# A change to a kernel

A Trainium2 kernel in raw Bass. Each change is traced through the code before it is run; then its result is given, and at the end why.

## The inputs

From the reference program:

~~~python
kernel_name = 'mk_gnn_resnorm_d2_gnn_r8_4d85a6'
~~~

The reference program's inputs, by name, type and shape:

~~~text
x: float32 [6250, 128]
src: int32 [200000]
dst: int32 [200000]
L0_gnn_W: float32 [128, 128]
L0_gnn_att: float32 [1, 4, 64]
L1_gnn_linA_w: float32 [3, 128, 256]
L1_gnn_linA_b: float32 [3, 128]
L1_gnn_linB_w: float32 [3, 1, 128]
L1_gnn_linB_b: float32 [3, 1]
L1_gnn_lin_w: float32 [3, 128, 256]
L1_gnn_lin_b: float32 [3, 128]
L1_gnn_gamma: float32 [2, 128]
L1_gnn_beta: float32 [2, 128]
L1_gnn_final_w: float32 [128, 128]
L1_gnn_final_b: float32 [128]
~~~

## The kernel

This version passes the check below. Parts that the changes do not touch are left out, as marked.

~~~python
from contextlib import ExitStack, contextmanager
import numpy as np
import concourse.bass as bass
from concourse import mybir
F32 = mybir.dt.float32
I32 = mybir.dt.int32
BF16 = mybir.dt.bfloat16
ALU = mybir.AluOpType
ACT = mybir.ActivationFunctionType
P = 128
T = 4
GE = P * T
# ... lines 13 to 23 stand in the diff
CH = 250
LOOKAHEAD = 4
SLOPE = 0.2
EPS = 1e-5
BIG = 1e30
C_LP, C_A2, C_A1, C_LH, C_B, C_AB = (P * n for n in range(6))
C_BB, C_LB, C_GA, C_BE = (P * 6 + n for n in range(4))
PW = P * 6 + 4
# ... lines 32 to 38 stand in the diff
PREP_IDX = PREP_MORE + 2 * T + 1
def reached(k0, off, n, done=None):
    if done is not None and not done["ahead"]:
        return False
    return not isinstance(k0, int) or k0 + off >= n
def node_steps(eng, turns, order, per=BU):
    def step(turn, off, new=True):
        for lag, stage in order:
            if reached(turn * per, off, lag) and (new or off < lag):
                stage(turn, off - lag)
    for turn in range(2):
        for off in range(per):
            step(turn, off)
    with eng.Fori(2, turns) as turn:
        for off in range(per):
            step(turn, off)
    for off in range(max(lag for lag, stage in order)):
        step(turns, off, new=False)
class Window:
    def __init__(self, g, node, n, w, q, k):
        self.g, self.node, self.n, self.w, self.q, self.k = g, node, n, w, q, k
def gnn_kernel(nc, x, src, dst, W0, att, linA_w, linA_b, linB_w, linB_b, lin_w, lin_b, gamma, beta, final_w, final_b,
               out):
    N, D = x.shape
    E = src.shape[0]
    L = linA_w.shape[0]
    NBLK = 50
    NP = NB * NBLK
    NF = N // NB
    NR = N - NF * NB
    RS = NR // 16 * 16
    assert D == P and N % (CH * BU) == 0 and NP >= N + W and (NF, NR) == (48, 106)
    CQ = 4
# ... lines 72 to 79 stand in the diff
    assert REST == U - 1
    assert NG % U == 0 and QP <= P and L * 4 * D + D <= U * T * 2 * D - NBLK * D
    QW = GE * CQ
    QF = E // QW
    QS = QF // 16 * 16
    QC = E - QF * QW
    NT = NBLK // BU
    TB = 3
# ... lines 88 to 91 left out
    TW = 2 * D
    NPAIR = NBLK // 2
    QB = 4
    FS = 4
# ... lines 96 to 99 left out
    NEM = -(-N // EMC)
    assert TW == 2 * D and 2 * TW == LHC == 512 and N % CH == 0
    NA = NP
    AC = max(NA, NBLK * TW // 2)
    C = D // H
    NW = 4 + 3 * L - 2
# ... lines 106 to 111 stand in the diff
    T1 = nc.dram_tensor("mp_rows", (NP, TW), F32, kind="Internal").ap()
    REL = nc.dram_tensor("rel_dst", (NG, GE), F32, kind="Internal").ap()
    REL16 = nc.dram_tensor("rel_dst16", (NG, GE), BF16, kind="Internal").ap()
    MORE = nc.dram_tensor("more_windows", (1, NG), I32, kind="Internal").ap()
    BASE = nc.dram_tensor("window_base", (1, NG), I32, kind="Internal").ap()
    with ExitStack() as ctx:
        def sb(name, shape, dt=F32):
            return ctx.enter_context(nc.sbuf_tensor(name, shape, dt))
        def sem(name):
            return ctx.enter_context(nc.semaphore(name))
        PS = [ctx.enter_context(nc.psum_tensor(f"ps{n}", [P, 512], F32)) for n in range(8)]
        xT = sb("xT", [P, NP])
        mh = sb("mh", [P, NA])
        acc = sb("acc", [P, 2, AC])
# ... lines 126 to 134 left out
        base_sb = per_group[0:1, :]
# ... lines 136 to 141 left out
        baseF = sb("baseF", [P, CQ])
        baseI = sb("baseI", [P, CQ], I32)
        moreF = sb("moreF", [P, CQ])
        moreI = sb("moreI", [P, 2, CQ], I32)
        G = sb("G", [P, U, T * TW])
        Grows = G[:, :, :].rearrange("p u (t c) -> p u t c", t=T)
        rel16 = G[0:QP, 0, 0:QW // 2].bitcast(BF16)
        ring = sb("ring", [P, 8, GE])
        relbc = ring[:, 0, :]
        relbc16 = ring[:, 0:4, :].bitcast(BF16).rearrange("p a (b e) -> p (a b) e", b=2)
        selT = ring[:, 4:8, :]
        pen = sb("pen", [P, 2, GE])
# ... lines 154 to 159 stand in the diff
        weighted = sb("weighted", [P, 4, T * D])
        R = weighted[:, 0:2, :]
        ex4 = sb("ex4", [P, 2, T * H])
        mx = sb("mx", [P, 4, 2])
        sm = sb("sm", [P, 4, S, 2])
        sm16 = sb("sm16", [P, 4, S - 1, 2], BF16)
        rhs16 = sb("rhs16", [P, 2, S, 2 * H], BF16)
        dg = sb("dg", [P, 2, S, W], BF16)
        e8 = sb("e8", [P, 2, T, 2 * H])
        den4 = sb("den4", [H, 2, W])
        al = sb("al", [P, 2, 4, T * H])
        mnew = sb("mnew", [P, 2, W])
        dd = sb("dd", [P, 4, 2 * W])
        ee = sb("ee", [P, 4, 2 * W])
        tt = sb("tt", [P, 2, 2, 2 * W])
# ... lines 175 to 182 stand in the diff
        awinP = [PS[4 + b][0:W, 0:D] for b in range(2)]
        flat = ring[:, :, :].rearrange("p a b -> p (a b)")
        def room(lo, width):
            return flat[:, lo:lo + BU * width].rearrange("p (u c) -> p u c", u=BU)
        tbl = flat[:, 0:4 * TB * TW].rearrange("p (u b c) -> p u b c", u=4, b=TB)
        xcols = flat[:, 4 * TB * TW:4 * TB * TW + 2 * TB * NB].rearrange("p (u n) -> p u n", u=2)
# ... lines 189 to 226 left out
        ident = sb("ident", [P, P])
# ... lines 228 to 253 left out
        rel_stored = sem("rel_stored")
# ... lines 255 to 262 left out
        t0_ps = sem("t0_ps")
        tbl_act = sem("tbl_act")
        tbl_dve = sem("tbl_dve")
# ... lines 266 to 277 stand in the diff
                    "ee R nd tt acc").split()}
        gat_sems["al"] = [sem(f"gat_al{n}") for n in range(4)]
        mp_sems = {name: sem(f"mp_{name}") for name in (
                    "selT sel hwin win awin hk hidden part logit gate selw agg acc").split()}
# ... lines 282 to 318 stand in the diff
        x_idx = sem("x_idx")
        x_rows = sem("x_rows")
        x_win = sem("x_win")
        x_shift = sem("x_shift")
# ... lines 323 to 329 stand in the diff
        ln_numT = sem("ln_numT")
        ln_den = sem("ln_den")
        ln_rden = sem("ln_rden")
# ... lines 333 to 363 left out
        def nodes(turn, off, per=BU):
# ... lines 365 to 377 left out
        def node(b):
# ... lines 379 to 409 left out
        def extra_windows(eng, q):
            before = windows_before(eng, q)
            total = windows_before(eng, 1)
            with eng.If(total > 0):
                eng.wait_ge(x_counted, 1)
                eng.sem_inc(waited, 1)
                with eng.Fori(0, NG) as g:
                    count = eng.value_load(more[0:1, bass.ds(g, 1)], min_val=0, max_val=N // W)
                    earlier = eng.value_load(first[0:1, bass.ds(g, 1)], min_val=0, max_val=MAXW)
                    base = eng.value_load(base_sb[0:1, bass.ds(g, 1)], min_val=0, max_val=N - 1)
# ... lines 420 to 426 left out
        def _(sp):
# ... lines 428 to 446 left out
            def store_table(j):
                lo, n = TB * j, len(triple(j))
# ... lines 449 to 475 left out
            def load_params():
                with nc.allow_non_contiguous_dma(reason="columns of small weights"):
                    sp.dma_start(fbcol[:, :], col(final_b)).then_inc(weights_loaded, 16)
                    sp.dma_start(params[:, :, C_B:C_B + D],
                                 linB_w.rearrange("l o k -> (o l) k").partition_broadcast(P)).then_inc(weights_loaded, 16)
                    sp.dma_start(params[:, :, C_AB:C_AB + D], linA_b.partition_broadcast(P)).then_inc(weights_loaded, 16)
                    sp.dma_start(params[:, :, C_BB:C_BB + 1], linB_b.partition_broadcast(P)).then_inc(weights_loaded, 16)
# ... lines 483 to 486 left out
                            sp.dma_start(params[:, l, C_BE:C_BE + 1], col(beta[l, :])).then_inc(weights_loaded, 16)
            sp.wait_ge(counts_loaded, 32)
            sp.wait_ge(rel_stored, 32)
# ... lines 490 to 499 stand in the diff
            def gat_offsets(k0, off):
                if reached(k0, off, U):
# ... lines 502 to 517 stand in the diff
                gat_body(turn * U)
            gat_body(LAST, REST)
# ... lines 520 to 528 stand in the diff
                    sp.wait_ge(ln_y, n + (off - BU + 1))
                rows = NB if n + off < NF else RS
                if n + off == NF:
                    sp.dma_start(xrows[RS:NR, u, :], x[NF * NB + RS:N, :]).then_inc(x_tail, 16)
                    sp.wait_ge(x_tail, 48)
                first = min(n + off, NF) * NB
                sp.dma_start(xrows[0:rows, u, :], x[first:first + rows, :]).then_inc(x_in[u], 16)
            sp.wait_ge(gat["acc"], GR)
            for b in range(NBLK):
                load_x(b // BL, b % BL)
            for l in range(L):
                kl = l * GR
                km = kl + windows_before(sp, l)
                for q in range(NQ):
                    lo, n = QB * q, len(blocks(q))
                    sp.wait_ge(l_rows, l * NPAIR + (lo + n) // 2)
                    sp.dma_start(T1[lo * NB:(lo + n) * NB, :].rearrange("(b n) c -> n b c", n=NB),
                                 rows_all[:, lo * TW:(lo + n) * TW].rearrange("n (b c) -> n b c", c=TW)).then_inc(t1_out, 16)
                def offsets(k0, off):
# ... lines 548 to 565 left out
            for u in range(NQ):
                lo, n, k = QB * u, len(final_blocks(u)), u % FS
# ... lines 568 to 577 left out
        def _(pool):
# ... lines 579 to 590 left out
            def gather(table, to, tiles, off, before, freed):
                u = off % U
                if freed is not None:
                    pool.wait_ge(freed[0], freed[1])
                pool.wait_ge(idx_ready, before + off + 1)
                pool.sem_inc(waited, 1)
                for t in range(tiles):
                    pool.indirect_dma_start(
                        out=to[:, t, :], out_offset=None, in_=table,
                        in_offset=bass.IndirectOffsetOnAxis(ap=idx[:, T * u + t:T * u + t + 1], axis=0),
                    ).then_inc(gathered[u], 16)
# ... lines 602 to 621 left out
            def ln_residual(turn, off):
# ... lines 623 to 625 left out
                nc.gpsimd.tensor_tensor(grows[0:NB, u, :], grows[0:NB, u, :], xrows[0:NB, u, :],
                    ALU.add).then_inc(ln_y, 1)
            node_steps(pool, NT // 2, ((5, ln_residual),), BL)
            for l in range(L):
                kl = l * GR
# ... lines 631 to 639 stand in the diff
                    for off in range(V):
                        layer_gather(turn * V, off)
                for off in range(REST):
                    layer_gather(LAST, off)
                with extra_windows(pool, l + 1) as at:
                    gather_extra(T1, at)
        @block.scalar
        def _(act):
            for n in range(BU):
                lo, hi = n * NT, min((n + 1) * NT, NF)
# ... lines 650 to 653 left out
            act.dma_start(xall[RS:NR, NF, :], x[NF * NB + RS:N, :]).then_inc(x_tail, 16)
            act.wait_ge(weightsT_ps, 1)
            nc.scalar.copy(WT[:, :], PS[0][:, 0:D]).then_inc(weightsT_kept, 1)
# ... lines 657 to 662 left out
            def table_rows(j):
# ... lines 664 to 668 left out
                nc.scalar.copy(tbl[:, j % 4, 0:n, 0:D], out_bank(j)[:, :, 0:D]).then_inc(tbl_act, 1)
                nc.scalar.copy(si_all[:, TB * j:TB * j + n, :], out_bank(j)[:, :, D + H:TO]).then_inc(tbl_act, 1)
            table_x(0)
            act.wait_ge(wa_ps, 1)
            nc.scalar.copy(rhs0[:, D:TO], PS[0][:, 2 * D:2 * D + 2 * H]).then_inc(weightsT_kept, 1)
# ... lines 674 to 678 left out
            def copy_idx(k0, off):
                nc.scalar.copy(idx[:, T * (off % U):T * (off % U) + T],
                               idx_all[:, bass.ds(k0 * T + off * T, T)]).then_inc(idx_ready, 1)
            act.wait_ge(prep, PREP_IDX)
            for off in range(LOOKAHEAD):
                copy_idx(0, off)
            for l in range(L):
                act.wait_ge(weightsT_ps, l + 2)
# ... lines 687 to 692 stand in the diff
                act.wait_ge(done["selT"], k0 + (off + 1))
                nc.scalar.activation(pen[:, off % 2, :], selT16[:, off % 4, :], ACT.Identity, bias=negbig[:, 0:1],
                                     scale=BIG).then_inc(done["pen"], 1)
            def gat_den4(k0, off, done=gat):
                if reached(k0, off, 2, done):
                    act.wait_ge(done["nd"], k0 + (off - 1))
                act.wait_ge(done["den"], k0 + (off + 1))
                nc.scalar.copy(den4[:, off % 2, :], PS[4 + off % 2][0:H, 2 * W:3 * W]).then_inc(done["den4"], 1)
            def gat_exp(k0, off, done=gat):
                act.wait_ge(done["dd"], 2 * k0 + (2 * off + 2))
                nc.scalar.activation(ee[:, off % 4, :], dd[:, off % 4, :], ACT.Exp).then_inc(done["ee"], 1)
                if reached(k0, off, 2, done):
                    act.wait_ge(done["den"], k0 + (off - 1))
                    act.wait_ge(done["R"], k0 + (off - 1))
                act.wait_ge(done["al"][3], k0 + (off + 1))
                nc.scalar.activation(PS[6 + off % 2][:, :].rearrange("p (s c) -> p s c", c=C),
                                     al[:, off % 2, 3, :].unsqueeze(2).to_broadcast([P, T * H, C]),
                                     ACT.Exp).then_inc(done["ex"], 1)
                nc.scalar.activation(ex4[:, off % 2, :], al[:, off % 2, 3, :], ACT.Exp).then_inc(done["ex4"], 1)
# ... lines 712 to 723 stand in the diff
                if off < stop:
                    gat_pen(k0, off)
                if reached(k0, off, 2) and off - 2 < stop:
                    gat_exp(k0, off - 2)
                if reached(k0, off, 3) and off - 3 < stop:
                    gat_den4(k0, off - 3)
            for off in range(U):
                gat_step(0, off)
            with act.Fori(1, NG // U - 1) as turn:
# ... lines 733 to 737 left out
            def copy_idx_extra(at):
                act.wait_ge(x_free, at.w + (at.q + 1))
                nc.scalar.copy(xidx[:, :], idx_all[:, bass.ds(at.g * T, T)]).then_inc(x_idx, 1)
            with extra_windows(act, 0) as at:
                copy_idx_extra(at)
                for stage in (gat_pen, gat_exp, gat_den4):
                    stage(GR + at.n, 0, one_by_one(gat_sems, at.w))
            def ln_block(turn, off):
# ... lines 746 to 748 left out
                nc.scalar.copy(gblk[:, off % BU, :, :], acc[:, :, nodes(turn, off, BL)]).then_inc(ln_blk, 1)
# ... lines 750 to 756 left out
            def ln_to_x1(turn, off):
                act.wait_ge(ln_x1T, turn * BL + (off + 1))
                nc.scalar.activation(xT[:, nodes(turn, off, BL)], PS[spare(off)][:, 0:NB], ACT.Identity,
                                     bias=fbcol[:, 0:1]).then_inc(ln_x1, 1)
            def ln_to_h(turn, off):
                nc.scalar.copy(hT[:, nodes(turn, off, BL)], PS[spare(off)][:, 0:NB]).then_inc(ln_h, 1)
# ... lines 763 to 769 stand in the diff
                for off in range(U - LOOKAHEAD):
                    idx_ahead(l + 1, 0, off, U)
                act.wait_ge(t1_out, 16 * NQ * (l + 1))
                for c in range(NLH):
                    at = lh_nodes(c)
                    act.wait_ge(l_lh_ps, l * NLH + c + 1)
                    nc.scalar.copy(acc[:, 0, at], lh_bank(c)[:, 0:at.stop - at.start]).then_inc(l_init, 1)
                def keep_window(k0, off, done=mp):
                    if reached(k0, off, 4, done):
                        act.wait_ge(done["hk"], km + k0 + (off - 3))
                    act.wait_ge(done["win"], km + k0 + (off + 1))
                    nc.scalar.copy(awin[:, off % 4, :], awinP[off % 2]).then_inc(done["awin"], 1)
                def gate_of(k0, off, done=mp):
# ... lines 783 to 828 stand in the diff
                with act.Fori(1, BODIES) as turn:
# ... lines 830 to 836 stand in the diff
                        stage(GR + at.n, 0, one_by_one(mp_sems, at.w))
                act.wait_ge(mp["acc"], km + GR)
                act.sem_inc(waited, 1)
# ... lines 840 to 854 left out
            def f_scale(u):
# ... lines 856 to 858 left out
                for n, b in enumerate(final_blocks(u)):
                    rows = final_rows(b)
# ... lines 861 to 869 left out
        def _(dve):
            v = nc.vector
            done = [0]
            def then(ins):
                done[0] += 1
                ins.then_inc(prep, 1)
                dve.wait_ge(prep, done[0])
# ... lines 877 to 900 left out
            then(v.tensor_scalar(dh[:, :], iotaF[:, 0:H], pF[:, 2:3], None, ALU.is_equal))
            then(v.tensor_scalar(dn[:, :], iotaF[:, 0:W], pF[:, 1:2], None, ALU.is_equal))
            assert done[0] == PREP_CONST
            dve.wait_ge(dst_loaded, 48)
            then(v.tensor_copy(dstF, dstI))
            dst_g = dstF.rearrange("q (c e) -> q c e", c=CQ)
# ... lines 907 to 912 stand in the diff
            then(v.tensor_single_scalar(rel16.rearrange("q (c t p) -> q c p t", c=CQ, t=T),
                                        relF.rearrange("q (c p t) -> q c p t", c=CQ, t=T), NONE16, ALU.min))
            assert done[0] == PREP_REL16
            dve.wait_ge(src_loaded, 48)
            then(v.tensor_copy(srcF, srcI))
            assert done[0] == PREP_SRC
# ... lines 919 to 951 left out
            base, held = {}, {}
# ... lines 953 to 966 left out
            def gat_selT(k0, off, done=gat):
                if reached(k0, off, 4, done):
                    dve.wait_ge(done["e8"], k0 + (off - 3))
                    dve.wait_ge(done["pen"], k0 + (off - 3))
                dve.wait_ge(*done["offsets"](0, k0, off))
# ... lines 972 to 976 left out
            def gat_mx(k0, off, done=gat):
# ... lines 978 to 980 left out
                dve.wait_ge(done["sjT"], k0 + (off + 1))
                dve.wait_ge(done["pen"], k0 + (off + 1))
                if reached(k0, off, 1, done):
                    dve.wait_ge(done["mx"], k0 + off)
                dve.sem_inc(waited, 1)
# ... lines 986 to 998 stand in the diff
                dve.wait_ge(done["ma"], k0 + (off + 1))
                v.tensor_copy(sm16[:, off % 4, 0, :], sm[:, off % 4, 0, :]).then_inc(done["hi"], 1)
            def gat_r1(k0, off, done=gat):
                dve.wait_ge(done["hi"], k0 + (off + 1))
                v.tensor_tensor(sm[:, off % 4, 1, :], sm[:, off % 4, 0, :], sm16[:, off % 4, 0, :],
                                ALU.subtract).then_inc(done["r1"], 1)
            def gat_mid(k0, off, done=gat):
                dve.wait_ge(done["r1"], k0 + (off + 1))
                v.tensor_copy(sm16[:, off % 4, 1, :], sm[:, off % 4, 1, :]).then_inc(done["mid"], 1)
            def gat_r2(k0, off, done=gat):
                dve.wait_ge(done["mid"], k0 + (off + 1))
                v.tensor_tensor(sm[:, off % 4, 2, :], sm[:, off % 4, 1, :], sm16[:, off % 4, 1, :],
                                ALU.subtract).then_inc(done["r2"], 1)
            def gat_rhs(k0, off, done=gat):
                if reached(k0, off, 2, done):
                    dve.wait_ge(done["e8"], k0 + (off - 1))
                dve.wait_ge(done["r2"], k0 + (off + 1))
# ... lines 1016 to 1074 left out
            def gat_tt(k0, off, done=gat):
# ... lines 1076 to 1081 left out
                if reached(k0, off, 1, done):
                    dve.wait_ge(done["acc"], k0 + off)
# ... lines 1084 to 1087 left out
            def gat_acc(k0, off, done=gat):
                t2 = tt[:, off % 2, :, :].rearrange("p a (s n) -> p a s n", s=2)
                dve.wait_ge(done["tt"], 2 * k0 + (2 * off + 2))
                v.tensor_tensor(held["run"], t2[:, 0, :, :], t2[:, 1, :, :], ALU.add).then_inc(done["acc"], 1)
# ... lines 1092 to 1095 left out
            def gat_step(k0, off, stop=U):
                for lag, stage in gat_order:
                    if reached(k0, off, lag) and off - lag < stop:
                        stage(k0, off - lag)
            dve.wait_ge(prep, PREP_IDX + 3)
# ... lines 1101 to 1106 stand in the diff
            with dve.Fori(1, NG // U - 1) as turn:
                k0 = turn * U
                load_bases(k0, -U, U)
                for off in range(U):
                    gat_step(k0, off)
            load_bases(LAST, -U, U)
            for off in range(REST + 5):
                gat_step(LAST, off, REST)
            def make_extra_sel(at, tile, rows, node, selT_done, sel_done, window):
# ... lines 1116 to 1120 left out
                dve.wait_ge(*window)
                v.tensor_scalar(tile[0:rows, 0, :].rearrange("n (t p) -> n p t", t=T),
                                relbc[0:rows, :].rearrange("n (p t) -> n p t", t=T),
                                shift[0:rows, 0:1], node, ALU.subtract, ALU.is_equal).then_inc(selT_done, 1)
# ... lines 1125 to 1211 left out
            for l in range(L):
                kl = l * GR
                km = kl + windows_before(dve, l)
# ... lines 1215 to 1248 left out
                def mp_hwin(k0, off, done=mp):
                    if reached(k0, off, 4, done):
                        dve.wait_ge(done["win"], km + k0 + (off - 3))
                    v.tensor_copy(hwin[:, off % 4, :], hT[:, bass.ds(base[off], W)]).then_inc(done["hwin"], 1)
                def mp_selT(k0, off, done=mp):
                    if reached(k0, off, 4, done):
                        dve.wait_ge(done["hk"], km + k0 + (off - 3))
                    dve.wait_ge(*done["offsets"](l + 1, k0, off))
                    v.tensor_tensor(selT[0:W, off % 4, :], relbc16[0:W, off % U, :],
                                    nodeP[0:W, :].to_broadcast([W, GE]), ALU.is_equal).then_inc(done["selT"], 1)
                def mp_sel(k0, off, done=mp):
                    rel4 = rel_all[:, bass.ds(k0 * T + off * T, T)].unsqueeze(2).to_broadcast([P, T, W])
                    v.tensor_tensor(selP[:, off % 4, :].rearrange("p (t n) -> p t n", t=T),
# ... lines 1262 to 1275 stand in the diff
                    if reached(k0, off, 4, done):
                        dve.wait_ge(done["gate"], km + k0 + (off - 3))
                    dve.wait_ge(done["hidden"], km + k0 + (off + 1))
                    for t in range(T):
                        v.scalar_tensor_tensor(junk[:, P * t:P * t + P], pen[:, off % 2, P * t:P * t + P], 0.0,
# ... lines 1281 to 1283 left out
                def mp_C(k0, off, done=mp):
                    dve.wait_ge(done["gate"], km + k0 + (off + 1))
                    one = selP[:, off % 4, :] if done["ahead"] else sel[:, 0, :]
                    v.tensor_tensor(selw[:, off % 4, :].rearrange("p (t n) -> p t n", t=T),
                                    one.rearrange("p (t n) -> p t n", t=T),
                                    gate[:, off % 4, :].unsqueeze(2).to_broadcast([P, T, W]),
                                    ALU.mult).then_inc(done["selw"], 1)
# ... lines 1291 to 1295 left out
                    v.tensor_tensor(run, run, PS[2 + off % 2][:, 0:W], ALU.add).then_inc(done["acc"], 1)
                mp_order = ((1, mp_hidden), (4, mp_E), (0, mp_selT), (1, mp_logit), (2, mp_C), (0, mp_sel))
                def step(k0, off, stop=U):
                    if stop == V or off + 1 < stop:
                        mp_hwin(k0, off + 1)
                    for lag, stage in mp_order:
                        if reached(k0, off, lag) and off - lag < stop:
                            stage(k0, off - lag)
# ... lines 1304 to 1363 left out
        def _(pe):
            mm, tr = nc.tensor.matmul, nc.tensor.transpose
# ... lines 1366 to 1399 left out
            mm(PS[0][:, 2 * D:2 * D + 2 * H], WT[:, :], ablk[:, :], start=True, stop=True).then_inc(wa_ps, 1)
# ... lines 1401 to 1410 left out
                tbl_kept(pe, j)
            for l in range(L):
                for n, c in enumerate((3 * D, D, 0, 2 * D)):
# ... lines 1414 to 1426 stand in the diff
            def gat_e8(k0, off, done=gat):
                b = off % 2
                if reached(k0, off, 2, done):
                    pe.wait_ge(done["mkept"], k0 + (off - 1))
                    pe.wait_ge(done["e8s"], k0 + (off - 1))
                pe.wait_ge(done["selT"], k0 + (off + 1))
# ... lines 1433 to 1436 left out
                pe.wait_ge(done["dg"], k0 + (off + 1))
                for s in range(S):
                    i = mm(PS[2 + b][:, P:P + W], headrep[:, :], dg[:, b, s, :], start=(s == 0), stop=(s == S - 1))
                i.then_inc(done["e8"], 1)
            def gat_den(k0, off, done=gat):
# ... lines 1442 to 1444 left out
                pe.wait_ge(done["sel"], k0 + (off + 1))
                pe.wait_ge(done["ex4"], k0 + (off + 1))
# ... lines 1447 to 1449 left out
                i.then_inc(done["den"], 1)
            def gat_nd(k0, off, done=gat):
                b = off % 2
                pe.wait_ge(done["den4"], k0 + (off + 1))
                mm(PS[4 + b][:, W:2 * W], rep4[:, :], den4[:, b, :], start=True, stop=True)
                pe.wait_ge(done["R"], k0 + (off + 1))
                for t in range(T):
                    i = mm(PS[4 + b][:, 0:W], R[:, b, D * t:D * t + D], sel[:, off % U, W * t:W * t + W],
                           start=(t == 0), stop=(t == T - 1))
                i.then_inc(done["nd"], 1)
            def gat_step(k0, off, stop=U):
                for lag, stage in ((0, gat_sjT), (3, gat_den), (4, gat_nd), (1, gat_e8)):
                    if reached(k0, off, lag) and off - lag < stop:
                        stage(k0, off - lag)
            for off in range(U):
                gat_step(0, off)
            with pe.Fori(1, NG // U - 1) as turn:
                k0 = turn * U
                for off in range(U):
                    gat_step(k0, off)
            for off in range(REST + 4):
                gat_step(LAST, off, REST)
            with extra_windows(pe, 0) as at:
                for stage in (gat_sjT, gat_e8, gat_den, gat_nd):
                    stage(GR + at.n, 0, one_by_one(gat_sems, at.w))
            def ln_turn(turn, off):
# ... lines 1476 to 1480 left out
                mm(PS[u][0:NB, P:P + H], gblk[:, u, 1, :], dsel[:, :], start=True, stop=True).then_inc(ln_numT, 1)
# ... lines 1482 to 1491 left out
            for l in range(L):
                kl = l * GR
                km = kl + windows_before(pe, l)
# ... lines 1495 to 1521 left out
                def mp_win(k0, off, done=mp):
                    if reached(k0, off, 2, done):
                        pe.wait_ge(done["awin"], km + k0 + (off - 1))
                    pe.wait_ge(done["hwin"], km + k0 + (off + 1))
                    mm(awinP[off % 2], hwin[:, off % 4, :], w[:, C_A1:C_A1 + D], start=True,
                       stop=True).then_inc(done["win"], 1)
                def mp_hk(k0, off, done=mp):
                    if reached(k0, off, 2, done):
                        pe.wait_ge(done["hidden"], km + k0 + (off - 1))
                    pe.wait_ge(done["awin"], km + k0 + (off + 1))
                    pe.wait_ge(done["selT"], km + k0 + (off + 1))
                    for t in range(T):
                        i = mm(PS[off % 2][:, D * t:D * t + D], selT[0:W, off % 4, P * t:P * t + P],
                               awin[:, off % 4, :], start=True, stop=True)
                    i.then_inc(done["hk"], 1)
                def mp_agg(k0, off, done=mp):
                    if reached(k0, off, 2, done):
# ... lines 1539 to 1545 stand in the diff
                    if stop == V or off + 1 < stop:
                        mp_win(k0, off + 1)
                    if reached(k0, off, 3) and off - 3 < stop:
                        mp_agg(k0, off - 3)
                    if off < stop:
                        mp_hk(k0, off)
# ... lines 1552 to 1559 left out
                with extra_windows(pe, l + 1) as at:
                    for stage in (mp_win, mp_hk, mp_agg):
                        stage(GR + at.n, 0, one_by_one(mp_sems, at.w))
# ... lines 1563 to 1588 left out
~~~

## The check

Each version is built for the chip and then run in the instruction-level simulator with its race detector on. The run must end, and the outputs must be finite and agree with the reference within bounds. A version can fail by a data race, a semaphore race, a deadlock, NaN or inf, wrong values, a read of memory that it has not written, or a refusal by the build. The simulator fills memory that was never written with NaN and refuses most reads of bytes that still belong to an earlier tile.

## Change 1, to the kernel above

~~~diff
--- before.py
+++ after.py
@@ -13,11 +13,9 @@
 W = 32
 S = 3
 H = 4
+AL = 8
 U = 8
 V = 4 * U
-ROWS = 8
-FAR = {19: 0}
-NEAR = {3: 1}
 NB = 128
 BU = 5
 BL = 2 * BU
@@ -32,7 +30,7 @@
 PREP_IDENT = 3
 PREP_ABLK = PREP_IDENT + 6
 PREP_CONST = PREP_ABLK + 13
-PREP_REL = PREP_CONST + 5
+PREP_REL = PREP_CONST + 7
 PREP_REL16 = PREP_REL + 1
 PREP_SRC = PREP_REL16 + 1
 PREP_MORE = PREP_SRC + 5
@@ -72,8 +70,7 @@
     QP = -(-E // (GE * CQ))
     NG = QP * CQ
     BODIES = NG // V
-    LANES = len(FAR) + len(NEAR)
-    assert NG == BODIES * V + U and V == 2 * P // ROWS and (BODIES * V + max(NEAR) + 1) * GE <= E
+    assert NG == BODIES * V + U
     GR = -(-E // GE)
     LAST = NG - U
     REST = GR - LAST
@@ -106,6 +103,10 @@
     IW = N // W + 2
     MAXW = (L + 1) * NG * (N // W)
     PADDST = 16 * N
+    PH = W // AL
+    NW8 = -(-N // W)
+    BASEMASK = (1 << (N - 1).bit_length()) - AL
+    assert P == W * H and 2 * NW8 <= 512 and P < NW8 <= 2 * P and NW8 * W <= NP and (NW8 + 1) * P <= NA * H
     NONE16 = 255.0
     T0 = nc.dram_tensor("gat_rows", (NP, TW), F32, kind="Internal").ap()
     SI = nc.dram_tensor("gat_si", (NA * H, 1), F32, kind="Internal").ap()
@@ -154,6 +155,9 @@
         sel = sb("sel", [P, U, T * W])
         selw = sb("selw", [P, 4, T * W])
         selT16 = selT.bitcast(BF16)[:, :, 0:GE]
+        sirows = selT[:, :, GE // 2:GE].rearrange("p c (b r) -> p c b r", b=2)
+        siw = xT[:, 0:NW8 * W].rearrange("p (a c e) -> p c a e", c=PH, e=AL)[:, :, :, 0]
+        siP = [PS[6 + k][:, 0:2 * NW8].rearrange("p (c a) -> p c a", c=2) for k in range(2)]
         hwin = sb("hwin", [P, 4, W])
         awin = sb("awin", [W, 4, D])
         junk = sb("junk", [P, GE])
@@ -175,8 +179,6 @@
         logit = sb("logit", [P, 4, T])
         wP = PS[6][:, 0:D]
         gate = sb("gate", [P, 4, T])
-        lone = acc[:, 1, 0:LANES * T * TW].rearrange("p (k t c) -> p k t c", k=LANES, t=T)
-        lone_ids = acc[0:1, 1, LANES * T * TW:LANES * (T * TW + P)].bitcast(I32)
         selP = PS[7][:, :].rearrange("p (b c) -> p b c", b=4)
         iotaP = PS[6][:, 2 * D:2 * D + W]
         nodeP = PS[6][:, 3 * D:3 * D + 1]
@@ -266,12 +268,12 @@
         tbl_out = [sem(f"tbl_out{n}") for n in range(4)]
         t1_out = sem("t1_out")
         si_out = sem("si_out")
+        si_in = sem("si_in")
+        siw_ps = sem("siw_ps")
+        siw_kept = sem("siw_kept")
         idx_ready = sem("idx_ready")
         waited = sem("waited")
         gathered = [sem(f"gathered{n}") for n in range(U)]
-        rows_in = [[sem(f"rows_in{n}_{m}") for m in range(2)] for n in range(LANES)]
-        act_ids_in = sem("act_ids_in")
-        win_in = [sem(f"win_in{n}") for n in range(4)]
         offs_in = [sem(f"offs_in{n}") for n in range(2)]
         gat_sems = {name: sem(f"gat_{name}") for name in (
                     "selT sel pen sjT mx dg mxs ma hi r1 mid r2 e8s den den4 rhs e8 mnew dd mkept ex ex4 "
@@ -282,37 +284,10 @@
         def rows_landed(stage, k0, off):
             whole = 64 * (NG // U - (off % U == U - 1))
             return gathered[off % U], 8 * k0 + (stage * whole + 64 * (off // U + 1))
-        def window_landed(stage, k0, off):
-            whole = 16 * (NG // 4 - (off % 4 == 3))
-            return win_in[off % 4], 4 * k0 + (stage * whole + 16 * (off // 4 + 1))
         def offsets_landed(stage, k0, off):
             return offs_in[off // 4 % 2], 2 * k0 + (stage * 2 * NG + 16 * (off // U + 1))
-        def lane(k0, off):
-            if off % V in FAR:
-                return FAR[off % V]
-            return NEAR.get(off % V) if not (isinstance(k0, int) and k0 == 0) else None
-        def slot(k0, off):
-            return Grows[:, off % U, :, :] if lane(k0, off) is None else lone[:, lane(k0, off), :, :]
-        def gathers_landed(stage, k0, off):
-            if stage == 0 or off % U not in NEAR:
-                return rows_landed(stage, k0, off)
-            earlier = 8 * NG + (stage - 1) * (7 * BODIES * V + 64)
-            so_far = (0, 48, 112, 160, 224)[off // U + 1] + 16
-            if isinstance(k0, int):
-                return gathered[off % U], earlier + so_far + 7 * k0
-            return gathered[off % U], 7 * k0 + (earlier + so_far)
-        def single_rows_landed(stage, k0, off):
-            n, l = lane(k0, off), stage - 1
-            return rows_in[n][l // 2], 64 * k0 + 16 * P * (BODIES * (l % 2) + (off % V in FAR))
-        def all_landed(stage, k0, off):
-            both = [gathers_landed(stage, k0, off)]
-            if stage == 0 or lane(k0, off) is None:
-                return both
-            return both + [single_rows_landed(stage, k0, off)]
-        def lone_sources(k0, at):
-            return src[bass.ds(k0 * GE + at * GE, GE)].rearrange("(p t) -> t p", t=T)[T - 1:T, :]
-        gat = dict(ahead=True, rows=all_landed, window=window_landed, offsets=offsets_landed, **gat_sems)
-        mp = dict(ahead=True, rows=all_landed, window=window_landed, offsets=offsets_landed, **mp_sems)
+        gat = dict(ahead=True, rows=rows_landed, offsets=offsets_landed, **gat_sems)
+        mp = dict(ahead=True, rows=rows_landed, offsets=offsets_landed, **mp_sems)
         x_total = sem("x_total")
         x_counted = sem("x_counted")
         x_scan = sem("x_scan")
@@ -323,7 +298,7 @@
         x_rel = sem("x_rel")
         x_free = sem("x_free")
         def one_by_one(sems, w):
-            return dict(ahead=False, rows=lambda stage, k0, off: [(x_rows, w * 64 + 64)],
+            return dict(ahead=False, rows=lambda stage, k0, off: (x_rows, w * 64 + 64),
                                    window=lambda stage, k0, off: (x_win, w * 32 + 32),
                                    offsets=lambda stage, k0, off: (x_win, w * 32 + 32), **sems)
         ln_blk = sem("ln_blk")
@@ -490,10 +465,11 @@
             sp.wait_ge(si_out, 16 * len(SIB))
             for u in range(4):
                 sp.wait_ge(tbl_out[u], 16 * triples_out(u))
-            sp_regs = [sp.alloc_register(f"sp_base{n}") for n in range(U)]
-            def load_starts(k0):
-                sp.load(sp_regs, base_sb[0:1, bass.ds(k0, U)])
-                return [sp.snap(reg, min_val=0, max_val=N - 1) for reg in sp_regs]
+            for c in range(PH):
+                for b, (lo, hi) in enumerate(((0, P), (P, NW8))):
+                    sp.dma_start(sirows[0:hi - lo, c, b, :],
+                                 SI[AL * H * c + P * lo:AL * H * c + P * hi, :]
+                                 .rearrange("(a r) o -> a (r o)", r=P)).then_inc(si_in, 16)
             def offsets_of_four(k0, off, rows):
                 return (relbc16[0:rows, off % U:off % U + 4, :].rearrange("p a e -> p (a e)"),
                         REL16[bass.ds(k0 + off, 4), :].rearrange("a e -> (a e)").partition_broadcast(rows))
@@ -502,16 +478,9 @@
                     sp.wait_ge(gat["selT"], k0 + (off - 4))
                 to, of = offsets_of_four(k0, off, P)
                 sp.dma_start(to, of).then_inc(offs_in[off // 4], 16)
-            def gat_window(k0, off, start):
-                if reached(k0, off, 4):
-                    sp.wait_ge(gat["rhs"], k0 + (off - 3))
-                sp.dma_start(sm[:, off % 4, 0, 0:1], SI[bass.ds(start * H, W * H), :]).then_inc(win_in[off % 4], 16)
             def gat_body(k0, stop=U):
-                starts = load_starts(k0)
-                for off in range(stop):
-                    if off % 4 == 0:
-                        gat_offsets(k0, off)
-                    gat_window(k0, off, starts[off])
+                for off in range(0, stop, 4):
+                    gat_offsets(k0, off)
             gat_body(0)
             load_params()
             with sp.Fori(1, NG // U - 1) as turn:
@@ -520,9 +489,10 @@
             with extra_windows(sp, 0) as at:
                 sp.wait_ge(x_free, at.w + (at.q + 1))
                 sp.sem_inc(waited, 1)
-                sp.dma_start(relbc, REL[bass.ds(at.g, 1), :].rearrange("o e -> (o e)")
-                             .partition_broadcast(P)).then_inc(x_win, 16)
-                sp.dma_start(sm[:, 0, 0, 0:1], SI[bass.ds(at.node * H, W * H), :]).then_inc(x_win, 16)
+                for half in range(2):
+                    sp.dma_start(relbc[half * (P // 2):(half + 1) * (P // 2), :],
+                                 REL[bass.ds(at.g, 1), :].rearrange("o e -> (o e)")
+                                 .partition_broadcast(P // 2)).then_inc(x_win, 16)
             def load_x(turn, off):
                 n, u = turn * BL, off % BU
                 if n + off >= BU:
@@ -631,9 +601,8 @@
                 km = kl + windows_before(pool, l)
                 pool.wait_ge(t1_out, 16 * NQ * (l + 1))
                 def layer_gather(k0, off):
-                    tiles = T if lane(k0, off) is None else T - 1
                     freed = (mp["agg"], km + k0 + (off - U + 1)) if reached(k0, off, U) else None
-                    gather(T1, slot(k0, off), tiles, off, kl + k0 + GR, freed)
+                    gather(T1, Grows[:, off % U, :, :], T, off, kl + k0 + GR, freed)
                 for off in range(V):
                     layer_gather(0, off)
                 with pool.Fori(1, BODIES) as turn:
@@ -687,6 +656,10 @@
                 nc.scalar.copy(params[:, l, C_LP:C_LP + 4 * D], PS[1 + l][:, :]).then_inc(weightsT_kept, 1)
             act.wait_ge(weightsT_ps, L + 2)
             nc.scalar.copy(fwT[:, :], PS[0][:, 0:D]).then_inc(weightsT_kept, 1)
+            act.wait_ge(rel_stored, 32)
+            for k in range(2):
+                act.wait_ge(siw_ps, k + 1)
+                nc.scalar.copy(siw[:, 2 * k:2 * k + 2, :], siP[k]).then_inc(siw_kept, 1)
             def gat_pen(k0, off, done=gat):
                 if reached(k0, off, 2, done):
                     act.wait_ge(done["mx"], k0 + (off - 1))
@@ -712,12 +685,11 @@
             def idx_ahead(stage, k0, off, stop):
                 if off < (U if stop == REST else stop) and (off + LOOKAHEAD < stop or off + LOOKAHEAD >= U):
                     if reached(k0, off, U - LOOKAHEAD):
-                        act.wait_ge(*gathers_landed(stage, k0, off + LOOKAHEAD - U))
+                        act.wait_ge(*rows_landed(stage, k0, off + LOOKAHEAD - U))
                     elif stage > 0 and off + LOOKAHEAD < REST:
-                        act.wait_ge(*gathers_landed(stage - 1, LAST, off + LOOKAHEAD))
+                        act.wait_ge(*rows_landed(stage - 1, LAST, off + LOOKAHEAD))
                     elif stage > 0:
-                        act.wait_ge(*gathers_landed(stage - 1, LAST - U, off + LOOKAHEAD) if stage == 1 else
-                                    gathers_landed(stage - 1, LAST - V, V - U + off + LOOKAHEAD))
+                        act.wait_ge(*rows_landed(stage - 1, LAST - U, off + LOOKAHEAD))
                     copy_idx(k0, off + LOOKAHEAD)
             def gat_step(k0, off, stop=U):
                 idx_ahead(0, k0, off, stop)
@@ -763,7 +735,6 @@
             act.wait_ge(weights_loaded, 16 * NW)
             act.wait_ge(gat["acc"], GR)
             node_steps(act, NT // 2, ((0, ln_block), (7, ln_sqrt), (10, ln_to_x1), (10, ln_to_h)), BL)
-            act_regs = [act.alloc_register(f"act_row{n}") for n in range(ROWS)]
             for l in range(L):
                 kl = l * GR
                 km = kl + windows_before(act, l)
@@ -783,46 +754,13 @@
                     act.wait_ge(done["logit"], km + k0 + (off + 1))
                     nc.scalar.activation(gate[:, off % 4, :], logit[:, off % 4, :], ACT.Sigmoid,
                                          bias=params[:, l, C_BB:C_BB + 1]).then_inc(done["gate"], 1)
-                def eight_rows(n, part):
-                    lo = ROWS * part
-                    act.load(act_regs, lone_ids[:, P * n + lo:P * n + lo + ROWS])
-                    for m, reg in enumerate(act_regs):
-                        node = act.snap(reg, min_val=0, max_val=N - 1)
-                        act.dma_start(lone[lo + m:lo + m + 1, n, T - 1, :],
-                                      T1[bass.ds(node, 1), :]).then_inc(rows_in[n][l // 2], 16)
-                def fetch_ids(n, k0, at):
-                    with nc.allow_non_contiguous_dma(reason="every fourth edge"):
-                        act.dma_start(lone_ids[:, P * n:P * n + P], lone_sources(k0, at)).then_inc(act_ids_in, 16)
-                def slot_and_ids(k0, off, earlier, ids):
-                    if reached(k0, off, V):
-                        act.wait_ge(mp["agg"], km + k0 + (earlier + 1))
-                    act.wait_ge(act_ids_in, l * (V * BODIES) + k0 + ids)
-                    act.sem_inc(waited, 1)
-                def lone_rows(k0, off):
-                    if off == 0:
-                        if reached(k0, off, 1):
-                            eight_rows(NEAR[3], 15)
-                        if not (isinstance(k0, int) and k0 == LAST):
-                            fetch_ids(FAR[19], k0, 19)
-                    elif off <= 16:
-                        if off == 1:
-                            slot_and_ids(k0, off, 19 - V, 16)
-                        eight_rows(FAR[19], off - 1)
-                        if off == 16:
-                            fetch_ids(NEAR[3], k0, 3 + V)
-                    else:
-                        if off == 17:
-                            slot_and_ids(k0, off, 3, 32)
-                        eight_rows(NEAR[3], off - 17)
-                def step(k0, off, stop=V, rows=True):
+                def step(k0, off, stop=V):
                     if reached(k0, off, U - LOOKAHEAD):
                         idx_ahead(l + 1, k0, off, stop)
                     if stop == V or off + 1 < stop:
                         keep_window(k0, off + 1)
                     if reached(k0, off, 1) and off - 1 < stop:
                         gate_of(k0, off - 1)
-                    if rows:
-                        lone_rows(k0, off)
                 keep_window(0, 0)
                 for off in range(V):
                     step(0, off)
@@ -830,7 +768,7 @@
                     for off in range(V):
                         step(turn * V, off)
                 for off in range(REST + 1):
-                    step(LAST, off, REST, off == 0)
+                    step(LAST, off, REST)
                 with extra_windows(act, l + 1) as at:
                     copy_idx_extra(at)
                     for stage in (keep_window, gate_of):
@@ -907,6 +845,8 @@
             then(v.tensor_reduce(moreF[0:QP, :], dst_g, mybir.AxisListType.X, ALU.min))
             then(v.tensor_single_scalar(baseF[0:QP, :], moreF[0:QP, :], float(N - 1), ALU.min))
             then(v.tensor_copy(baseI[0:QP, :], baseF[0:QP, :]))
+            then(v.tensor_single_scalar(baseI[0:QP, :], baseI[0:QP, :], BASEMASK, ALU.bitwise_and))
+            then(v.tensor_copy(baseF[0:QP, :], baseI[0:QP, :]))
             then(v.tensor_tensor(relF.rearrange("q (c e) -> q c e", c=CQ), dst_g,
                                  baseF[0:QP, :].unsqueeze(2).to_broadcast([QP, CQ, GE]), ALU.subtract))
             assert done[0] == PREP_REL
@@ -986,13 +926,13 @@
                 v.tensor_tensor_reduce(junk[:, :], PS[off % 2][:, :], pen[:, off % 2, :], 1.0, -BIG, ALU.add, ALU.max,
                                        m[:, 0:1]).then_inc(done["mx"], 1)
             def gat_mxs(k0, off, done=gat):
-                m, w = mx[:, off % 4, :], off % 4
-                dve.wait_ge(*done["window"](0, k0, off))
+                m, si = mx[:, off % 4, :], xT[:, bass.ds(base[off], 1)]
                 dve.wait_ge(done["mx"], k0 + (off + 1))
-                v.tensor_tensor(m[:, 1:2], m[:, 0:1], sm[:, w, 0, 0:1], ALU.add).then_inc(done["mxs"], 1)
+                v.tensor_copy(sm[:, off % 4, 0, 0:1], si).then_inc(done["mxs"], 1)
+                v.tensor_tensor(m[:, 1:2], m[:, 0:1], si, ALU.add).then_inc(done["mxs"], 1)
             def gat_ma(k0, off, done=gat):
                 m = mx[:, off % 4, :]
-                dve.wait_ge(done["mxs"], k0 + (off + 1))
+                dve.wait_ge(done["mxs"], 2 * k0 + (2 * off + 2))
                 v.scalar_tensor_tensor(sm[:, off % 4, 0, 1:2], m[:, 1:2], SLOPE, m[:, 1:2], ALU.mult,
                                        ALU.max).then_inc(done["ma"], 1)
             def gat_hi(k0, off, done=gat):
@@ -1101,6 +1041,7 @@
             dve.wait_ge(rel_stored, 32)
             dve.wait_ge(counts_loaded, 32)
             dve.wait_ge(acc_cleared, 2)
+            dve.wait_ge(siw_kept, 2)
             load_bases(0, 0, U)
             for off in range(U):
                 gat_step(0, off)
@@ -1262,14 +1203,13 @@
                                     iotaP.unsqueeze(1).to_broadcast([P, T, W]), rel4,
                                     ALU.is_equal).then_inc(done["sel"], 1)
                 def mp_hidden(k0, off, done=mp):
-                    for landed in done["rows"](l + 1, k0, off):
-                        dve.wait_ge(*landed)
+                    dve.wait_ge(*done["rows"](l + 1, k0, off))
                     if reached(k0, off, 2, done):
                         dve.wait_ge(done["logit"], km + k0 + (off - 1))
                     dve.wait_ge(done["hk"], km + k0 + (off + 1))
                     v.tensor_tensor(pen[:, off % 2, :].rearrange("p (t c) -> p t c", t=T),
                                     PS[off % 2][:, :].rearrange("p (t c) -> p t c", t=T),
-                                    slot(k0, off)[:, :, D:2 * D], ALU.add).then_inc(done["hidden"], 1)
+                                    Grows[:, off % U, :, D:2 * D], ALU.add).then_inc(done["hidden"], 1)
                 def mp_logit(k0, off, done=mp):
                     if reached(k0, off, 1, done):
                         dve.wait_ge(done["logit"], km + k0 + off)
@@ -1414,13 +1354,18 @@
                     i = tr(PS[1 + l][:, n * D:n * D + D], wraw[:, l, c:c + D], ident[:, :])
                 i.then_inc(weightsT_ps, 1)
             tr(PS[0][:, 0:D], fwraw, ident[:, :]).then_inc(weightsT_ps, 1)
+            pe.wait_ge(si_in, 16 * 2 * PH)
+            for c in range(PH):
+                for b, (lo, hi) in enumerate(((0, P), (P, NW8))):
+                    i = tr(siP[c // 2][:, c % 2, lo:hi], sirows[0:hi - lo, c, b, :], ident[0:hi - lo, 0:hi - lo])
+                if c % 2:
+                    i.then_inc(siw_ps, 1)
             pe.wait_ge(weightsT_kept, L + 3)
             pe.wait_ge(prep, PREP_IDX + 3)
             def gat_sjT(k0, off, done=gat):
                 if reached(k0, off, 2, done):
                     pe.wait_ge(done["mx"], k0 + (off - 1))
-                for landed in done["rows"](0, k0, off):
-                    pe.wait_ge(*landed)
+                pe.wait_ge(*done["rows"](0, k0, off))
                 for t in range(T):
                     i = tr(PS[off % 2][:, P * t:P * t + P], Grows[:, off % U, t, D:2 * D], ident[:, :])
                 i.then_inc(done["sjT"], 1)
@@ -1539,7 +1484,7 @@
                         pe.wait_ge(done["acc"], km + k0 + (off - 1))
                     pe.wait_ge(done["selw"], km + k0 + (off + 1))
                     for t in range(T):
-                        i = mm(PS[2 + off % 2][:, 0:W], slot(k0, off)[:, t, 0:D], selw[:, off % 4, W * t:W * t + W],
+                        i = mm(PS[2 + off % 2][:, 0:W], Grows[:, off % U, t, 0:D], selw[:, off % 4, W * t:W * t + W],
                                start=(t == 0), stop=(t == T - 1))
                     i.then_inc(done["agg"], 1)
                 def step(k0, off, stop=U):
~~~

### Trace

1. Hunks in order.
- Constants: `AL = 8` added; `ROWS`, `FAR`, `NEAR` removed.
- `PREP_REL` becomes `PREP_CONST + 7`.
- `LANES` removed, assert shortened.
- `PH`, `NW8`, `BASEMASK` and an assert added.
- New views: `sirows` in `ring`, `siw` in `xT`, `siP` in PS[6], PS[7].
- `lone`, `lone_ids` removed.
- Semaphores `si_in`, `siw_ps`, `siw_kept` added; `rows_in`, `act_ids_in`, `win_in` removed.
- Lane helpers removed; `rows=rows_landed` returns one pair, also in `one_by_one`.
- SP: eight DMAs SI to `sirows`; `gat_window` removed; the extra window loads `relbc` in two halves and no longer loads `sm`.
- Pool: every layer gather takes T tiles into `Grows`.
- ACT: two copies `siP` to `siw`; `idx_ahead` uses `rows_landed`; single-row DMAs removed.
- DVE: `baseI` masked; `gat_mxs` reads `xT` at `base[off]` and increments twice; `gat_ma` count doubled; `siw_kept` awaited; `mp_hidden` reads `Grows`.
- PE: eight transposes into `siP`; `gat_sjT`, `mp_agg` simplified.

2. Numbers. NF = 48 and NR = 106 give N = 6250, NP = NA = 6400. PH = 4, NW8 = ceil(6250/32) = 196. (6249).bit_length() = 13, so BASEMASK = 8184. Does the assert hold? 128 == 128, 392 <= 512, 128 < 196 <= 256, 6272 <= 6400, 197*128 = 25216 <= 25600. All five terms are true.

3. Prep count. The block after `PREP_CONST` had five `then(...)` calls (copy, reduce, min, copy, subtract); two more make seven, as `PREP_CONST + 7` says. Each is followed by `dve.wait_ge(prep, done[0])`. The mask is int32 in and out, in place on SBUF. The Trainium skill, "DVE: scalar operands, raw-bit mode, write accounting and state across instructions", states that AND is exact in raw-bit mode and the immediate is a raw 32-bit pattern. How the builder encodes the integer 8184 is not printed. `relF` now uses the aligned `baseF`, so offsets grow by at most 7. The lines deriving `more` (919 to 951) are left out.

4. Layout of `sirows`. `selT16` is the first GE bf16 elements of each `selT` slot, fp32 columns 0:256; `sirows` takes 256:512, split in two of 128. The offsets DMAs write ring slots 0 to 3 only. For c = 0: b = 0 reads SI[0:16384], b = 1 reads SI[16384:25088] into 68 partitions. For c = 3, b = 1: SI[16480:25184], inside 25600, nodes up to 6295. Are nodes 6250 to 6295 written? `si_all` is filled for blocks in triples, but the SI stores are left out. The old window read `SI[start * H, W * H]` could reach node 6280.

5. SP ordering. `tbl` is flat[0:3072] and `xcols` flat[3072:3840], both overlapping `sirows`. The DMAs follow `sp.wait_ge(rel_stored, 32)`, `sp.wait_ge(si_out, 16 * len(SIB))` and all four `tbl_out` waits. Every table store has landed, each stored table derives from the matmul that consumed its `xcols`, and SI is complete. `si_in` reaches 8*16 = 128, and PE waits for `16 * 2 * PH` = 128, the full count, so partial sums cannot meet it.

6. Value check. `sirows[a, c, b, r]` = SI[32c + 128a' + r], node 8c + 32a' + r//4, head r%4. The transpose puts it at `siP[c // 2][r, c % 2, a']`. The copy places it in `xT` column 32a' + 8c. A base that is a multiple of 8 is 32a' + 8c for one pair, so `xT[:, base]` holds SI[4*base + r], the same 128 values the old DMA loaded. The largest base is 6248 = 32*195 + 8, with a' = 195 < 196. An extra window at base + 32k keeps alignment; how `base[0]` is set there is left out.

7. PSUM. Each `siP` is 392 fp32 columns, one bank; transposes write columns 0:128, 128:196, 196:324, 324:392, fp32, nothing accumulated. The Trainium skill, "TensorE: Matmul & The Clock Gate", states that matmuls complete in program order, so `siw_ps` = 1 after c = 1, b = 1 covers PS[6], and 2 covers PS[7]. ACT reads PS[6] while PE writes PS[7], different banks. Is earlier use of PS[6], PS[7] finished? PE passes `tbl_kept(pe, j)` for the last tables, two of which DVE keeps after its copies into `rel_all` and `idx_all`, the readers of `edge_columns`' transposes in those banks. `gat_exp` later writes PS[6 + off % 2] after `al[3]`, which DVE raises only after `siw_kept` = 2. That orders the overwrite.

8. Cycle? PE waits `si_in`, which needs SP's earlier waits (`counts_loaded`, `rel_stored`, `si_out`, `tbl_out`), all fed by prep and table work that precede the new code on each engine. ACT waits `siw_ps` after its last `weightsT_kept` increment, and PE raises `siw_ps` before `pe.wait_ge(weightsT_kept, L + 3)`. DVE waits `siw_kept` last. No engine waits on a later instruction of its waiter.

9. Writing `xT`. Who used it before? The added `act.wait_ge(rel_stored, 32)` covers the REL stores, and `act.wait_ge(prep, PREP_IDX)` covers prep. Which prep views live in `xT` is left out, as are the three increments up to `PREP_IDX + 3`. Later, `ln_to_x1` overwrites `xT` after `act.wait_ge(gat["acc"], GR)` and after ACT's extra windows, whose `gat_exp` waits on `dd`, downstream of `gat_mxs`. `x_in` rooms in `ring` load after `gat["acc"]`, long after the transposes read `sirows`.

10. Waits lost with `gat_window`: `gat["rhs"] >= k0 + off - 3` guarded `sm[:, off % 4, 0, 0:1]` against the readers of trip k-4 (`gat_mxs`, `gat_hi`, `gat_r1`, `gat_rhs`). The writer is now DVE itself. Take k = 4: the copy waits `mx >= 5`. `gat_mx(4)` waits `pen >= 5`; `gat_pen(4)` waits `selT >= 5`; `gat_selT(4)` waits `e8 >= 1`; `gat_e8(0)` reads `rhs16`, the product of `gat_rhs(0)`; its wait on `rhs` falls in lines 1433 to 1436, left out but needed by the unchanged data flow. For k = 100 the chain gives `e8 >= 97`, trip 96. The overwrite stays behind its readers.

11. `mxs`. Trip k raises it to 2k+1 and 2k+2; `gat_ma` waits 2, 4, and 2*GR at the end; extra windows continue at 2(GR + n) + 2. Both increments come from one in-order queue; the Trainium skill, "PSUM — Partial Sum Buffer", calls the VectorE queue strict FIFO. The two instructions write different tensors and share only a read. `gat_hi` reads column 0 after `ma`, which follows both. Does `base[off]` exist for negative off? `load_bases(k0, -U, U)` spans -8 to 7.

12. `x_win` still gains 32 per extra window from two DMAs on disjoint partitions, matching `w * 32 + 32`.

13. Gathers. Each adds 4*16 = 64 to `gathered[u]`. `rows_landed` gives 64 at k0 = 0, off = 0; at k0 = 32, off = 9 it gives 256 + 128 = 384, six gathers on slot 1 (1, 9, 17, 25, 33, 41). Slot 7 misses one per stage as REST = 7, which `whole` subtracts. In `idx_ahead`, stage 1, off = 3 waits `rows_landed(0, LAST - U, 7)` = 8(NG-16) + 64 = 64(NG/8 - 1), the stage's total on slot 7. `freed` waits `agg` of trip k-8, which follows `selw`, `gate`, `logit` and `hidden` of that trip, so both readers of the slot are done. The waits removed with `slot_and_ids` guarded only `lone`.

14. Weighing. No traced place leads to a failure. Open points rest on unprinted lines: SI coverage beyond node 6280, prep tenants of `xT`, `base[0]` in extra windows, and builder acceptance of the mask. The riskiest new access is the ACT copy into `siw`, closed by `act.wait_ge(rel_stored, 32)` and `act.wait_ge(siw_ps, k + 1)` before it and `dve.wait_ge(siw_kept, 2)` after. The version is expected to pass.

Verdict before the run: it passes the check (chance of passing: 70 in 100).

### Result

The version passed the check. It also gave the right result on a Trainium2 chip.

## Why change 1 passed

A near version failed with a data race:

~~~text
PsumBankConflict: PSUM bank conflict (core 0): DVE READ(ps2) and the earlier PE WRITE(ps2) both use PSUM bank 2, partitions 0-31, and nothing orders them: the earlier instruction is PE instruction #165 and engine DVE is only synchronized with PE instructions through #164.
Prior Instruction I-22641 :  PE Matmult wait:S[win_in2]>=16 out=[dt.float32@ps2_set+192:[[512, 128], [1, 1]]] in=[dt.float32@ident_set:[[128, 1], [1, 1]], dt.float32@selw_set+256:[[512, 1], [1, 128]]] start_tensor_calc=True stop_tensor_calc=True tile_size=(32, 128) tile_position=(0, 0)  update:S[gat_si_ps]++1
[cut]
~~~

From that version to this one (the hunks that bear on the fault; 12 others are left out):

~~~diff
--- before.py
+++ after.py
@@ -150,7 +155,8 @@
         sel = sb("sel", [P, U, T * W])
         selw = sb("selw", [P, 4, T * W])
-        sirow = selw[0:1, :, 0:W * H]
-        siP = [PS[2 + b][:, P + 2 * W:P + 2 * W + 1] for b in range(2)]
         selT16 = selT.bitcast(BF16)[:, :, 0:GE]
+        sirows = selT[:, :, GE // 2:GE].rearrange("p c (b r) -> p c b r", b=2)
+        siw = xT[:, 0:NW8 * W].rearrange("p (a c e) -> p c a e", c=PH, e=AL)[:, :, :, 0]
+        siP = [PS[6 + k][:, 0:2 * NW8].rearrange("p (c a) -> p c a", c=2) for k in range(2)]
         hwin = sb("hwin", [P, 4, W])
         awin = sb("awin", [W, 4, D])
@@ -494,7 +490,8 @@
                 sp.wait_ge(x_free, at.w + (at.q + 1))
                 sp.sem_inc(waited, 1)
-                sp.dma_start(relbc, REL[bass.ds(at.g, 1), :].rearrange("o e -> (o e)")
-                             .partition_broadcast(P)).then_inc(x_win, 16)
-                sp.dma_start(sm[:, 0, 0, 0:1], SI[bass.ds(at.node * H, W * H), :]).then_inc(x_win, 16)
+                for half in range(2):
+                    sp.dma_start(relbc[half * (P // 2):(half + 1) * (P // 2), :],
+                                 REL[bass.ds(at.g, 1), :].rearrange("o e -> (o e)")
+                                 .partition_broadcast(P // 2)).then_inc(x_win, 16)
             def load_x(turn, off):
                 n, u = turn * BL, off % BU
@@ -930,11 +927,11 @@
                                        m[:, 0:1]).then_inc(done["mx"], 1)
             def gat_mxs(k0, off, done=gat):
-                m, w = mx[:, off % 4, :], off % 4
-                dve.wait_ge(*done["window"](0, k0, off))
+                m, si = mx[:, off % 4, :], xT[:, bass.ds(base[off], 1)]
                 dve.wait_ge(done["mx"], k0 + (off + 1))
-                v.tensor_tensor(m[:, 1:2], m[:, 0:1], sm[:, w, 0, 0:1], ALU.add).then_inc(done["mxs"], 1)
+                v.tensor_copy(sm[:, off % 4, 0, 0:1], si).then_inc(done["mxs"], 1)
+                v.tensor_tensor(m[:, 1:2], m[:, 0:1], si, ALU.add).then_inc(done["mxs"], 1)
             def gat_ma(k0, off, done=gat):
                 m = mx[:, off % 4, :]
-                dve.wait_ge(done["mxs"], k0 + (off + 1))
+                dve.wait_ge(done["mxs"], 2 * k0 + (2 * off + 2))
                 v.scalar_tensor_tensor(sm[:, off % 4, 0, 1:2], m[:, 1:2], SLOPE, m[:, 1:2], ALU.mult,
                                        ALU.max).then_inc(done["ma"], 1)
@@ -1045,4 +1042,5 @@
             dve.wait_ge(counts_loaded, 32)
             dve.wait_ge(acc_cleared, 2)
+            dve.wait_ge(siw_kept, 2)
             load_bases(0, 0, U)
             for off in range(U):
@@ -1357,11 +1355,12 @@
                 i.then_inc(weightsT_ps, 1)
             tr(PS[0][:, 0:D], fwraw, ident[:, :]).then_inc(weightsT_ps, 1)
+            pe.wait_ge(si_in, 16 * 2 * PH)
+            for c in range(PH):
+                for b, (lo, hi) in enumerate(((0, P), (P, NW8))):
+                    i = tr(siP[c // 2][:, c % 2, lo:hi], sirows[0:hi - lo, c, b, :], ident[0:hi - lo, 0:hi - lo])
+                if c % 2:
+                    i.then_inc(siw_ps, 1)
             pe.wait_ge(weightsT_kept, L + 3)
             pe.wait_ge(prep, PREP_IDX + 3)
-            def gat_siT(k0, off, done=gat):
-                if reached(k0, off, 2, done):
-                    pe.wait_ge(done["si"], k0 + (off - 1))
-                pe.wait_ge(*window_landed(0, k0, off))
-                mm(siP[off % 2], sirow[:, off % 4, :], ident[0:1, 0:1], start=True, stop=True).then_inc(done["si_ps"], 1)
             def gat_sjT(k0, off, done=gat):
                 if reached(k0, off, 2, done):
~~~

The SI window values must reach DVE, and any route through PSUM can share a bank with another engine. The rule behind the message: two engines on one bank and quadrant at once collide even on disjoint columns, so PSUM is guarded by bank, not address.

The near version placed `siP = [PS[2 + b][:, P + 2 * W:P + 2 * W + 1]`, column 192, the `ps2_set+192` of the message. `gat_siT` wrote it on every trip; the input `selw_set+256` with `win_in2` marks trip 2. Its guards were `done["si"]` and `window_landed`, neither covering DVE's read of bank 2, likely the read of trip 0's `gat_e8` output. `gat_e8` writes that bank in both versions, behind its waits on `mkept` and `e8s`.

This version drops `gat_siT`. Eight transposes run once, after `pe.wait_ge(si_in, 16 * 2 * PH)` = 128, into `PS[6 + k]`. ACT copies each bank after `act.wait_ge(siw_ps, k + 1)`, when PE's transposes into that bank are complete. `dve.wait_ge(siw_kept, 2)` precedes every DVE GAT stage, so the `xT` reads and `gat_exp`'s later write of PS[6 + off % 2], through `al[3]`, follow the copies. `BASEMASK` = 8184 keeps every base a multiple of 8, a column the copies filled.

The trace in hindsight. Steps 6, 7 and 10 decided it: the column map 32a' + 8c, bank-by-bank ordering of `siP`, and the `selT`–`e8` chain replacing the lost `rhs` wait.

Step 5 says `tbl` and `xcols` are "both overlapping `sirows`". Recounted: `sirows` occupies flat columns 2304:2560, 2816:3072, 3328:3584, 3840:4096; `tbl` (0:3072) meets the first two and `xcols` (3072:3840) meets 3328:3584, so the claim holds.

One clause is off. Step 13 says the waits removed with `slot_and_ids` guarded only `lone`; the wait on `act_ids_in` guarded the reads of `lone_ids`, which the change also removes. The printed numbers of the other steps hold when recounted.

Among others, steps 3, 4, 6, 9, 10 and 11 rested on left-out lines. The pass settles, for these inputs, the mask's acceptance, SI coverage to node 6295, the tenants of `xT` and `base[off]` at negative offsets.

To carry over. When a change routes data through a new PSUM view, list every engine that touches that bank while the view is live and find a wait for each, since unused columns of a busy bank give no protection.
